# A change to a kernel

A Trainium2 kernel in raw Bass. Each change is traced through the code before it is run; then its result is given, and at the end why.

## The inputs

From the reference program:

~~~python
kernel_name = 'mk_gnn_preln_d2_gnn_r64_d02b62'
~~~

The reference program's inputs, by name, type and shape:

~~~text
x: float32 [50000, 128]
src: int32 [25000]
dst: int32 [25000]
edge_attr_128: float32 [25000, 128]
L0_gnn_W_pre: float32 [128, 256]
L0_gnn_b_pre: float32 [128]
L0_gnn_W_post: float32 [128, 1664]
L0_gnn_b_post: float32 [128]
L0_gnn_W_lin: float32 [128, 128]
L0_gnn_b_lin: float32 [128]
L1_gnn_W1: float32 [256, 256]
L1_gnn_b1: float32 [256]
L1_gnn_W2: float32 [256, 128]
L1_gnn_b2: float32 [128]
~~~

## The kernel

This version passes the check below. Parts that the changes do not touch are left out, as marked.

~~~python
import math
import concourse.bass as bass
from concourse import mybir
ALU = mybir.AluOpType
ACT = mybir.ActivationFunctionType
F32 = mybir.dt.float32
BF16 = mybir.dt.bfloat16
F32R = mybir.dt.float32r
I32 = mybir.dt.int32
P = 128
TILES = 4
CHUNK = P * TILES
LN_EPS = 1e-5
STD_EPS = 1e-5
# ... lines 15 to 17 left out
SCALERS = 3
MX, MN, ME, SD = range(AGGS)
def build(nc, x, src, dst, edge_attr, w_pre, b_pre, w_post, b_post, w_lin, b_lin, w1, b1, w2, b2, out):
    N, F = x.shape
    E = src.shape[0]
    HID = w1.shape[1]
    assert F == P and HID == 2 * P and N >= CHUNK and N < FAR
    NODE_CHUNKS = -(-N // CHUNK)
    EDGE_CHUNKS = -(-E // CHUNK)
    ROWS = 2 * EDGE_CHUNKS
# ... lines 28 to 31 left out
    LAST_EDGE_ROWS = E - (EDGE_CHUNKS - 1) * CHUNK
# ... lines 33 to 36 left out
    def sb(name, shape, dt=F32):
        return nc.alloc_sbuf_tensor(name, shape, dt)
    bank = [nc.alloc_psum_tensor(f"bank{i}", [P, CHUNK], F32) for i in range(8)]
    sems = {}
    def sem(name):
        if name not in sems:
            sems[name] = nc.alloc_semaphore(name)
        return sems[name]
    ident = sb("ident", [P, P])
    w_pre_sb = sb("w_pre_sb", [P, 2 * P])
    attr = sb("attr", [P, 4, TILES, P])
    w_post_sb = attr[:].rearrange("p s j f -> p (s j f)")[:, 0:13 * P]
# ... lines 49 to 54 stand in the diff
    w1_hi = sb("w1_hi", [P, 2, HID], F32R)
    w1_lo = sb("w1_lo", [P, 2, HID], F32R)
    w2_sb = sb("w2_sb", [P, 2, P])
    w1_attr = sb("w1_attr", [P, HID])
# ... lines 59 to 93 left out
    scale = sb("scale", [P, 2, ROWS, 2])
    nx1 = sb("nx1", [P, 2, TILES, P])
    nx1b = sb("nx1b", [P, 4, TILES, P])
# ... lines 97 to 103 stand in the diff
    nsd1 = sb("nsd1", [P, 2, TILES])
    nrs1 = sb("nrs1", [P, 2, TILES])
    nbn2 = sb("nbn2", [P, 2, TILES, 6])
    nmv2 = sb("nmv2", [P, 2, TILES, 2])
    nsd2 = sb("nsd2", [P, 2, TILES])
    nrs2 = sb("nrs2", [P, 2, TILES])
    nms2 = sb("nms2", [P, 2, TILES])
    xs = sb("xs", [P, 4, TILES, P])
    nx = xs
    xd = sb("xd", [P, 4, TILES, P])
    xdc = sb("xdc", [P, 4, TILES, P])
    nxc = xdc[:, 2:4]
    keep = sb("keep", [P, 4, CHUNK], BF16)
    reset = sb("reset", [P, 4, CHUNK], BF16)
    lift = sb("lift", [P, 4, CHUNK], BF16)
    inv = sb("inv", [P, 4, CHUNK])
    idx = sb("idx", [P, 4, 2, TILES], I32)
    stats_go = sb("stats_go", [P, 1])
    gather_go = sb("gather_go", [P, 1])
    oidx = sb("oidx", [P, 4, TILES], I32)
    amp_att = sb("amp_att", [P, 4, 2, TILES])
    bn1 = sb("bn1", [P, 2, 2 * TILES, 6])
# ... lines 126 to 138 stand in the diff
    run_min = sb("run_min", [P, 2, CHUNK])
    run_sum = sb("run_sum", [P, 2, CHUNK])
    run_sq = sb("run_sq", [P, 2, CHUNK])
    run_attr = sb("run_attr", [P, 2, CHUNK])
    mean_b = sb("mean_b", [P, CHUNK])
    mean_b2 = sb("mean_b2", [P, CHUNK])
    sq_mean = sb("sq_mean", [P, CHUNK])
    var = sb("var", [P, CHUNK])
    var_pos = sb("var_pos", [P, CHUNK])
    attr_mean = sb("attr_mean", [P, 2, CHUNK])
    part = sb("part", [P, 2, P])
    part2 = sb("part2", [P, 2, P])
    x1 = nx1
    x1b = nx1b
    bn2 = sb("bn2", [P, 2, TILES, 6])
# ... lines 154 to 158 left out
    h2t = nh2t
    h2l = nh2l
# ... lines 161 to 167 stand in the diff
    def run_passes(eng, node_step, edge_step):
        for k in range(N_LO, N_LOOP):
            node_step(k, 0)
        with eng.Fori(0, N_LOOPS) as i:
            for u in range(NU):
                node_step(N_LOOP + u, i)
        for k in range(N_LOOP + N_LOOPS * NU, N_HI):
            node_step(k, 0)
            if k - N_HI >= E_LO:
                edge_step(k - N_HI, 0)
# ... lines 178 to 184 left out
    def node(c):
        return 0 <= c < NODE_CHUNKS
    def edge(c):
        return 0 <= c < EDGE_CHUNKS
# ... lines 189 to 191 left out
    with nc.Block() as block:
        @block.sync
        def _(sp):
# ... lines 195 to 224 left out
            def node_step(k, i):
                c = k + 6
                if node(c):
                    if c >= 4:
# ... lines 229 to 235 stand in the diff
                        sp.wait_ge(sem(f"n_stored{(c - 1) % 2}"), 16 * ((c - 1) // 2 + 1))
                    sp.dma_start(node_rows(out, c, i), nout[:, c % 2]).then_inc(sem(f"n_stored{c % 2}"), 16)
            def edge_step(k, i):
                c = k + 4
                if edge(c):
# ... lines 241 to 247 left out
                    for dst_sb, row in ((keep, keep_row), (reset, reset_row), (lift, lift_row), (inv, inv_row)):
                        sp.dma_start(dst_sb[:, s, :],
                                     row[bass.ds(c * CHUNK + i * (EU * CHUNK), CHUNK)]
                                     .rearrange("(a w) -> a w", a=1).to_broadcast([P, CHUNK])).then_inc(m, 16)
                    a = sem(f"e_attr_in{s}")
                    if c < EDGE_CHUNKS - 1:
                        rows = edge_attr[bass.ds(c * CHUNK + i * (EU * CHUNK), CHUNK), :]
# ... lines 255 to 264 left out
        def _(pool):
            fixed = sem("ident_ready")
# ... lines 267 to 272 left out
            def node_step(k, i):
                c = k
                if node(c):
# ... lines 276 to 280 left out
                    pool.tensor_tensor(nx1b[:, c % 4], nx1[:, c % 2], b2_all[:], ALU.add).then_inc(sem("n_x1b"), 1)
                c = k + 2
                if node(c):
# ... lines 284 to 290 stand in the diff
                    pool.wait_ge(sem("e_mixed"), TILES * (c + 1) + TILES * EU * i)
                    if c >= 4:
                        pool.wait_ge(sem("e_out"), c - 3 + EU * i)
                    if c == 0:
                        pool.wait_ge(sem("n_out"), NODE_CHUNKS)
                    pool.tensor_tensor(x1b[:, c % 4], x1[:, c % 2], b2_all[:], ALU.add).then_inc(sem("e_x1b"), 1)
                c = k + 2
                if edge(c):
                    pool.wait_ge(sem(f"e_gathered{c % 4}"), 16 * 2 * TILES * (c // 4 + 1) + 16 * 2 * TILES * i)
                    if c == 2:
                        pool.wait_ge(sem("n_x1"), NODE_CHUNKS)
                    if c >= 4:
                        pool.wait_ge(sem("e_mixed"), TILES * (c - 3) + TILES * EU * i)
                    pool.tensor_tensor(xdc[:, c % 4], xd[:, c % 4], edge_const[:], ALU.add).then_inc(sem("e_xdc"), 1)
                    t = bass.ds(2 * c + (2 * EU) * i, 2)
                    pool.tensor_copy(amp_att[:, c % 4].rearrange("p w (r h) -> p w r h", h=2), scale[:, :, t, :]).then_inc(sem("e_scale"), 1)
# ... lines 307 to 323 left out
                        pool.wait_ge(sem("n_norm1"), NODE_CHUNKS)
# ... lines 325 to 327 left out
                        pool.wait_ge(sem("e_norm1"), c - 3 + EU * i)
                        pool.wait_ge(sem("e_norm1d"), c - 3 + EU * i)
# ... lines 330 to 355 left out
                        pool.wait_ge(sem("e_u_psum"), 2 * (c - 1) + 2 * EU * i)
# ... lines 357 to 364 left out
        def _(pe):
# ... lines 366 to 370 left out
            pe.wait_ge(sem("weights_copied"), 1)
            for b in range(13):
                mm = pe.matmul(bank[1 + b // 4][:, b % 4 * P:(b % 4 + 1) * P], w_post_sb[:, b * P:(b + 1) * P], w_lin_t[:],
# ... lines 374 to 377 left out
            pe.wait_ge(sem("comb_copied"), 1)
            pe.wait_ge(sem("lone_std_ready"), 1)
            for s in range(SCALERS):
                mm = pe.matmul(bank[6][:, 0:P], lone_std[:, s, :], comb_agg[:, SD, s, :], start=(s == 0), stop=(s == SCALERS - 1))
# ... lines 382 to 394 left out
            def node_step(k, i):
                c = k + 1
                if node(c):
                    pe.wait_ge(sem("n_norm1"), c + 1 + NU * i)
                    if c >= 1:
                        pe.wait_ge(sem("n_ht"), c + NU * i)
                    for j in range(TILES):
                        mm = pe.transpose(bank[0][:, j * P:(j + 1) * P], nh[:, c % 2, j, :], ident[:])
                    mm.then_inc(sem("n_turn1"), 1)
                c = k - 1
                if node(c):
                    pe.wait_ge(sem("n_norm2"), c + 1 + NU * i)
                    if c >= 1:
                        pe.wait_ge(sem("n_h2l"), c + NU * i)
# ... lines 409 to 415 stand in the diff
                        pe.wait_ge(sem("n_out"), c + NU * i)
                    for j in range(TILES):
                        for m in range(2):
                            mm = pe.matmul(bank[5][:, j * P:(j + 1) * P], nut[:, c % 2, m, j * P:(j + 1) * P], w2_sb[:, m, :],
                                           start=(m == 0), stop=(m == 1))
                    mm.then_inc(sem("n_out_psum"), 1)
                c = k + 1
                if node(c):
# ... lines 424 to 426 left out
                    for j in range(TILES):
# ... lines 428 to 434 stand in the diff
                        if c >= 1:
                            pe.wait_ge(sem("n_ut"), 2 * c - 1 + m + 2 * NU * i)
# ... lines 437 to 443 stand in the diff
                    pe.wait_ge(sem("n_out"), NODE_CHUNKS)
                if c == 0 and j == 1:
                    pe.wait_ge(sem("n_ut"), 2 * NODE_CHUNKS)
                if j >= 2:
                    pe.wait_ge(sem("e_mixed"), TILES * c + j - 1 + TILES * EU * i)
                elif c >= 1:
                    pe.wait_ge(sem("e_mixed"), TILES * (c - 1) + j + 3 + TILES * EU * i)
                cols = slice(j * P, (j + 1) * P)
                for a in range(AGGS):
                    if j == 0:
                        pe.wait_ge(sem(f"e_agg{a}"), c + 1 + EU * i)
# ... lines 455 to 462 stand in the diff
                    pe.wait_ge(sem("e_norm1"), c + 1 + EU * i)
                    if c == 0:
                        pe.wait_ge(sem("n_ht"), NODE_CHUNKS)
                        pe.wait_ge(sem("n_x1"), NODE_CHUNKS)
                    if c >= 3:
                        pe.wait_ge(sem("e_h2l"), c - 2 + EU * i)
                    for j in range(TILES):
                        mm = pe.transpose(bank[0][:, j * P:(j + 1) * P], hs[:, c % 2, j, :], ident[:])
                    mm.then_inc(sem("e_turned_s"), 1)
                    pe.wait_ge(sem("e_norm1d"), c + 1 + EU * i)
                    if c >= 3:
                        pe.wait_ge(sem("e_ut"), 2 * (c - 2) + 2 * EU * i)
                    for j in range(TILES):
                        mm = pe.transpose(bank[1][:, j * P:(j + 1) * P], hd[:, c % 2, j, :], ident[:])
                    mm.then_inc(sem("e_turned_d"), 1)
                c = k
                if edge(c):
                    pe.wait_ge(sem(f"e_attr_in{c % 4}"),
                               16 * (c // 4 + 1) + 16 * i + (16 if c == EDGE_CHUNKS - 1 else 0))
                    if c == 0:
                        pe.wait_ge(sem("n_h2l"), NODE_CHUNKS)
                    if c >= 1:
                        pe.wait_ge(sem("e_attr_run"), c + EU * i)
                    for j in range(TILES):
                        mm = pe.transpose(bank[2][:, j * P:(j + 1) * P], attr[:, c % 4, j, :], ident[:])
                    mm.then_inc(sem("e_turned_attr"), 1)
                    layer0(c, 0, i)
                c = k + 1
                if edge(c):
# ... lines 492 to 495 left out
                    pe.matmul(bank[3][:], ws_t[:], hst[:, c % 2, :], start=True, stop=True).then_inc(sem("e_b_psum"), 1)
# ... lines 497 to 503 stand in the diff
                    if not edge(k + 1) and c >= 1:
                        pe.wait_ge(sem("e_h2l"), c + EU * i)
                    for j in range(TILES):
                        mm = pe.transpose(bank[0][:, j * P:(j + 1) * P], h2[:, c % 2, j, :], ident[:])
                    mm.then_inc(sem("e_turned2"), 1)
                c = k
                if edge(c):
# ... lines 511 to 517 stand in the diff
                    for m, b in ((0, 7), (1, 1)):
# ... lines 519 to 529 stand in the diff
                c = k - 1
                if edge(c):
                    pe.wait_ge(sem("e_ut"), 2 * (c + 1) + 2 * EU * i)
                    for j in range(TILES):
                        for m in range(2):
                            mm = pe.matmul(bank[7][:, j * P:(j + 1) * P], ut[:, c % 2, m, j * P:(j + 1) * P], w2_sb[:, m, :],
                                           start=(m == 0), stop=(m == 1))
                    mm.then_inc(sem("e_out_psum"), 1)
# ... lines 538 to 542 left out
        def _(act):
            act.wait_ge(sem("count_ready"), 1)
            act.activation(to_turn[0:ROWS, 3, :], count[0:ROWS, :], ACT.Ln, bias=1.0).then_inc(sem("amp_ready"), 1)
            act.wait_ge(sem("eps_ready"), 1)
            def node_step(k, i):
# ... lines 548 to 551 left out
                        act.wait_ge(sem("n_rs2"), c - 1 + NU * i)
# ... lines 553 to 555 left out
                    act.wait_ge(sem("n_turn1"), c + 1 + NU * i)
# ... lines 557 to 560 left out
                if node(c):
                    act.wait_ge(sem("n_turn2"), c + 1 + NU * i)
                    if c >= 2:
                        act.wait_ge(sem("n_u_psum"), 2 * (c - 1) + 2 * NU * i)
                    act.activation(nh2t[:, c % 2, :], bank[2][:], ACT.Relu).then_inc(sem("n_h2t"), 1)
                c = k + 3
                if node(c):
                    act.wait_ge(sem("n_mv1"), c + 1 + NU * i)
                    if c >= 2:
                        act.wait_ge(sem("n_rs1"), c - 1 + NU * i)
                    act.activation(nsd1[:, c % 2, :], nmv1[:, c % 2, :, 1], ACT.Sqrt, bias=eps_col[:]).then_inc(sem("n_sd1"), 1)
                c = k
                if node(c):
                    b = c % 2
                    act.wait_ge(sem("n_ms2"), c + 1 + NU * i)
                    if c >= 2:
                        act.wait_ge(sem("n_turn2"), c - 1 + NU * i)
                    for j in range(TILES):
# ... lines 579 to 585 stand in the diff
                        if c >= 2:
                            act.wait_ge(sem("n_out_psum"), c - 1 + NU * i)
                        act.activation(nut[:, c % 2, m, :], bank[6 + m][:], ACT.Relu, bias=b1_col[:, m:m + 1]).then_inc(sem("n_ut"), 1)
            def edge_step(k, i):
                c = k - 1
                if edge(c):
# ... lines 592 to 594 left out
                    act.activation(sd2[:, c % 2, :], mv2[:, c % 2, :, 1], ACT.Sqrt, bias=eps_col[:]).then_inc(sem("e_sd2"), 1)
                c = k + 1
                if edge(c):
                    act.wait_ge(sem("e_turned_s"), c + 1 + EU * i)
                    if c == 0:
                        act.wait_ge(sem("n_y_psum"), NODE_CHUNKS)
# ... lines 601 to 605 left out
                        act.wait_ge(sem("e_layer0"), TILES * (c - 1) + TILES * EU * i)
                    act.activation(hdt[:, c % 2, :], bank[1][:], ACT.Relu).then_inc(sem("e_hdt"), 1)
                c = k - 1
                if edge(c):
# ... lines 610 to 613 left out
                    for j in range(TILES):
                        last = act.activation(h2[:, b, j, :], x1[:, b, j, :], ACT.Identity,
                                              scale=rs2[:, b, j:j + 1], bias=ms2[:, b, j:j + 1])
                    last.then_inc(sem("e_norm2"), 1)
                c = k + 2
                if edge(c):
                    act.wait_ge(sem("e_mv1"), c + 1 + EU * i)
                    if c >= 2:
                        act.wait_ge(sem("e_rs1"), c - 1 + EU * i)
                    act.activation(sd1[:, c % 2, :], mv1[:, c % 2, :, 1], ACT.Sqrt, bias=eps_col[:]).then_inc(sem("e_sd1"), 1)
# ... lines 624 to 628 left out
                    act.activation(bsq[:, c % 2, :], bank[3][:], ACT.Square).then_inc(sem("e_bsq"), 1)
# ... lines 630 to 641 stand in the diff
                    if c >= 2:
                        act.wait_ge(sem("e_u_psum"), 2 * (c - 1) + 2 * EU * i)
                    act.activation(h2t[:, c % 2, :], bank[0][:], ACT.Relu).then_inc(sem("e_h2t"), 1)
                def hidden(m, b):
                    c = k - 1
                    act.wait_ge(sem("e_u_psum"), 2 * c + m + 1 + 2 * EU * i)
                    if c >= 2:
                        act.wait_ge(sem("e_out_psum"), c - 1 + EU * i)
                    act.activation(ut[:, c % 2, m, :], bank[b][:], ACT.Relu, bias=b1_col[:, m:m + 1]).then_inc(sem("e_ut"), 1)
# ... lines 651 to 668 left out
                        act.wait_ge(sem("e_layer0"), TILES * (c - 1) + TILES * EU * i)
# ... lines 670 to 672 left out
        def _(dve):
            chain = sem("dve_setup")
            done = [0]
            def after(ins):
                ins.then_inc(chain, 1)
                done[0] += 1
                dve.wait_ge(chain, done[0])
# ... lines 680 to 683 left out
            for s, v in enumerate((1.0, log2, 1.0 / log2)):
                last = dve.memset(lone_std[:, s, :], math.sqrt(STD_EPS) * v)
            last.then_inc(sem("lone_std_ready"), 1)
            dve.wait_ge(sem("weights_turned"), 1)
            dve.tensor_copy(w_lin_t[:], bank[0][:, 0:P])
            dve.tensor_copy(wd_t[:], bank[0][:, P:2 * P])
# ... lines 690 to 696 stand in the diff
            dve.tensor_copy(comb_x[:], bank[1][:, 0:P])
            for b in range(1, 13):
# ... lines 699 to 704 stand in the diff
                last.then_inc(sem("const_ready"), 1)
            dve.wait_ge(sem("const_ready"), TILES)
            dve.wait_ge(sem("const_psum"), 2)
            for j in range(TILES):
                last = dve.tensor_tensor(lone_const[:, j, :], bank[6][:, 0:P], edge_const[:, j, :], ALU.add)
                last.then_inc(sem("const_ready"), 1)
            R = slice(0, ROWS)
# ... lines 712 to 715 left out
            after(dve.tensor_copy(dst_f[R], dst_i[R]))
            dve.tensor_scalar(to_turn[R, 1, :], dst_f[R, 1:RW + 1], float(N - 1), None, ALU.min).then_inc(sem("to_turn_ready"), 1)
            dve.tensor_tensor(first[R], dst_f[R, 1:RW + 1], dst_f[R, 0:RW], ALU.not_equal)
            after(dve.tensor_tensor(final[R], dst_f[R, 1:RW + 1], dst_f[R, 2:RW + 2], ALU.not_equal))
            dve.tensor_scalar(keep_sb[R], first[R], -1.0, 1.0, ALU.mult, ALU.add)
            dve.tensor_scalar(reset_sb[R], first[R], RESET, None, ALU.mult)
            dve.tensor_scalar(lift_sb[R], first[R], -RESET, None, ALU.mult)
# ... lines 723 to 736 left out
            dve.scalar_tensor_tensor(count[R], pos1[R], 1.0, seg_start[R], ALU.add, ALU.subtract).then_inc(sem("count_ready"), 1)
            dve.wait_ge(sem("count_ready"), 1)
            dve.reciprocal(inv_count[R], count[R]).then_inc(sem("masks_done"), 1)
            dve.wait_ge(sem("amp_ready"), 1)
            dve.reciprocal(to_turn[R, 4, :], to_turn[R, 3, :]).then_inc(sem("to_turn_ready"), 2)
            for n in range(5):
                for h in range(2):
                    dve.wait_ge(sem("turned"), 2 * n + h + 1)
                    to = index[:, n, :, h] if n < 3 else scale[:, n - 3, :, h]
                    dve.tensor_copy(to, bank[h][:, 0:ROWS]).then_inc(sem("turned_out"), 1)
            def node_step(k, i):
                if node(k + 3):
                    c, b, s = k + 3, (k + 3) % 2, (k + 3) % 4
                    dve.wait_ge(sem(f"n_in{s}"), 16 * (c // 4 + 1) + 16 * i)
                    for j in range(TILES):
                        last = dve.bn_stats(nbn1[:, b, j, :], nx[:, s, j, :])
                    last.then_inc(sem("n_bn1"), 1)
                    dve.wait_ge(sem("n_bn1"), c + 1 + NU * i)
# ... lines 755 to 763 stand in the diff
                if node(k):
                    c, b = k, k % 2
                    dve.wait_ge(sem("n_sd2"), c + 1 + NU * i)
# ... lines 767 to 799 stand in the diff
                        dve.wait_ge(sem(f"n_stored{b}"), 16 * (c // 2) + 8 * NU * i)
                    dve.tensor_tensor(nout[:, b], bank[5][:].rearrange("p (j f) -> p j f", j=TILES), nx1b[:, c % 4],
                                      ALU.add).then_inc(sem("n_out"), 1)
                if node(k + 1):
# ... lines 804 to 809 left out
                    dve.tensor_tensor(nx1[:, b], bank[1][:].rearrange("p (j f) -> p j f", j=TILES), nxc[:, b],
                                      ALU.add).then_inc(sem("n_x1"), 1)
                    dve.wait_ge(sem("n_x1"), c + 1 + NU * i)
                    for j in range(TILES):
                        last = dve.bn_stats(nbn2[:, b, j, :], nx1[:, b, j, :])
                    last.then_inc(sem("n_bn2"), 1)
                    dve.wait_ge(sem("n_bn2"), c + 1 + NU * i)
                    dve.memset(stats_go[:], 0.0)
# ... lines 818 to 842 stand in the diff
                    for n, rows in ((0, xs), (1, xd)):
                        for j in range(TILES):
# ... lines 845 to 851 stand in the diff
                        dve.wait_ge(sem("e_norm2"), c - 1 + EU * i)
                    dve.reciprocal(rs2[:, b, :], sd2[:, b, :]).then_inc(sem("e_rs2"), 1)
                    dve.wait_ge(sem("e_rs2"), c + 1 + EU * i)
                    dve.scalar_tensor_tensor(ms2[:, b, :], mv2[:, b, :, 0], -1.0, rs2[:, b, :],
                                             ALU.mult, ALU.mult).then_inc(sem("e_ms2"), 1)
                if edge(k + 2):
                    b = k % 2
# ... lines 859 to 885 stand in the diff
                        dve.wait_ge(sem("e_attr_run"), c + EU * i)
                    if c >= 2:
                        dve.wait_ge(sem("e_attr_mean"), c - 1 + EU * i)
# ... lines 889 to 940 stand in the diff
                    dve.scalar_tensor_tensor(agg[:, b, ME, :], bank[4][:], b_pre_col[:], mean_b[:],
                                             ALU.add, ALU.add).then_inc(sem(f"e_agg{ME}"), 1)
# ... lines 943 to 945 left out
                        dve.wait_ge(sem("e_var_pos"), c + EU * i)
# ... lines 947 to 961 stand in the diff
                    if c == 0:
                        for n in range(2):
                            dve.wait_ge(sem(f"n_stored{n}"), 16 * ((NODE_CHUNKS - n + 1) // 2))
                    if c >= 2:
# ... lines 966 to 973 stand in the diff
            run_passes(dve, node_step, edge_step)
# ... lines 975 to 990 left out
~~~

## The check

Each version is built for the chip and then run in the instruction-level simulator with its race detector on. The run must end, and the outputs must be finite and agree with the reference within bounds. A version can fail by a data race, a semaphore race, a deadlock, NaN or inf, wrong values, a read of memory that it has not written, or a refusal by the build. The simulator fills memory that was never written with NaN and refuses most reads of bytes that still belong to an earlier tile.

## Change 1, to the kernel above

~~~diff
--- before.py
+++ after.py
@@ -49,6 +49,10 @@
     w_lin_sb = sb("w_lin_sb", [P, P])
     w_lin_t = sb("w_lin_t", [P, P])
     wd_t = sb("wd_t", [P, P])
+    wd_hi = sb("wd_hi", [P, P], F32R)
+    wd_lo = sb("wd_lo", [P, P], F32R)
+    comb_x_hi = sb("comb_x_hi", [P, P], F32R)
+    comb_x_lo = sb("comb_x_lo", [P, P], F32R)
     ws_t = sb("ws_t", [P, P])
     comb_x = sb("comb_x", [P, P])
     comb_agg = sb("comb_agg", [P, AGGS, SCALERS, P])
@@ -97,7 +101,7 @@
     nh2 = sb("nh2", [P, 2, TILES, P])
     nh2t = sb("nh2t", [P, 2, CHUNK], F32R)
     nut = sb("nut", [P, 2, 2, CHUNK])
-    nh2l = sb("nh2l", [P, CHUNK], F32R)
+    nh2l = sb("nh2l", [P, 2, CHUNK], F32R)
     nout = sb("nout", [P, 2, TILES, P])
     nbn1 = sb("nbn1", [P, 2, TILES, 6])
     nmv1 = sb("nmv1", [P, 2, TILES, 2])
@@ -126,13 +130,14 @@
     mv1 = sb("mv1", [P, 2, 2 * TILES, 2])
     sd1 = sb("sd1", [P, 2, 2 * TILES])
     rs1 = sb("rs1", [P, 2, 2 * TILES])
-    ms1 = sb("ms1", [P, 2, TILES])
+    ms1 = sb("ms1", [P, 2, 2 * TILES])
     hs = sb("hs", [P, 2, TILES, P])
     nh = hs
     hd = sb("hd", [P, 2, TILES, P])
     hst = sb("hst", [P, 2, CHUNK])
     nht = hst
-    hdt = sb("hdt", [P, 2, CHUNK])
+    hdt = sb("hdt", [P, 2, CHUNK], F32R)
+    hdl = sb("hdl", [P, 2, CHUNK], F32R)
     bsq = sb("bsq", [P, 2, CHUNK])
     run_max = sb("run_max", [P, 2, CHUNK])
     w1_sb = run_max[:].rearrange("p b (k h) -> p (b k) h", h=HID)[:, 0:2, :]
@@ -161,7 +166,7 @@
     ut = nut
     eout = nout
     NU, EU = 4, 4
-    N_LO, N_HI, N_LOOP = -6, NODE_CHUNKS + 2, 6
+    N_LO, N_HI, N_LOOP = -6, NODE_CHUNKS + 3, 6
     N_LOOPS = (NODE_CHUNKS - 7 - N_LOOP) // NU
     E_LO, E_HI, E_LOOP = -4, EDGE_CHUNKS + 2, 4
     E_LOOPS = (EDGE_CHUNKS - 5 - E_LOOP) // EU
@@ -229,7 +234,7 @@
                         sp.wait_ge(sem("n_norm1"), c - 3 + NU * i)
                         sp.wait_ge(sem("n_xc"), c - 3 + NU * i)
                     sp.dma_start(nx[:, c % 4], node_rows(x, c, i)).then_inc(sem(f"n_in{c % 4}"), 16)
-                c = k - 2
+                c = k - 3
                 if node(c):
                     sp.wait_ge(sem("n_out"), c + 1 + NU * i)
                     if c == NODE_CHUNKS - 1:
@@ -284,7 +289,14 @@
                     pool.wait_ge(sem(f"n_in{c % 4}"), 16 * (c // 4 + 1) + 16 * i)
                     if c >= 2:
                         pool.wait_ge(sem("n_x1"), c - 1 + NU * i)
+                    pool.wait_ge(sem("n_rs1"), c + 1 + NU * i)
+                    if c >= 2:
+                        pool.wait_ge(sem("n_turn1"), c - 1 + NU * i)
                     pool.tensor_tensor(nxc[:, c % 2], nx[:, c % 4], lone_const[:], ALU.add).then_inc(sem("n_xc"), 1)
+                    for j in range(TILES):
+                        last = pool.tensor_scalar(nh[:, c % 2, j, :], nx[:, c % 4, j, :], nmv1[:, c % 2, j, 0:1],
+                                                  nrs1[:, c % 2, j:j + 1], ALU.subtract, ALU.mult)
+                    last.then_inc(sem("n_norm1"), 1)
             def edge_step(k, i):
                 c = k - 1
                 if edge(c):
@@ -409,7 +421,7 @@
                     for j in range(TILES):
                         mm = pe.transpose(bank[2][:, j * P:(j + 1) * P], nh2[:, c % 2, j, :], ident[:])
                     mm.then_inc(sem("n_turn2"), 1)
-                c = k - 2
+                c = k - 3
                 if node(c):
                     pe.wait_ge(sem("n_ut"), 2 * (c + 1) + 2 * NU * i)
                     if c >= 1:
@@ -428,7 +440,7 @@
                         mm = pe.matmul(bank[1][:, j * P:(j + 1) * P], nht[:, c % 2, j * P:(j + 1) * P], comb_x[:],
                                        start=True, stop=True)
                     mm.then_inc(sem("n_y_psum"), 1)
-                c = k - 1
+                c = k - 2
                 if node(c):
                     pe.wait_ge(sem("n_h2l"), c + 1 + NU * i)
                     for m in range(2):
@@ -437,7 +449,7 @@
                         cols = slice(m * P, (m + 1) * P)
                         pe.matmul(bank[6 + m][:], w1_lo[:, 0, cols], nh2t[:, c % 2, :], start=True, stop=False)
                         pe.matmul(bank[6 + m][:], w1_hi[:, 0, cols], nh2t[:, c % 2, :], start=False, stop=False)
-                        pe.matmul(bank[6 + m][:], w1_hi[:, 0, cols], nh2l[:], start=False, stop=True).then_inc(sem("n_u_psum"), 1)
+                        pe.matmul(bank[6 + m][:], w1_hi[:, 0, cols], nh2l[:, c % 2, :], start=False, stop=True).then_inc(sem("n_u_psum"), 1)
             def layer0(c, j, i):
                 acc = bank[5 + j % 2]
                 if c == 0 and j == 0:
@@ -455,8 +467,10 @@
                     pe.matmul(acc[:, 0:SCALERS * P], agg[:, c % 2, a, cols],
                               comb_agg[:, a].rearrange("p s f -> p (s f)"), start=(a == 0), stop=False,
                               skip_group_check=True)
-                pe.matmul(acc[:, 0:P], hdt[:, c % 2, cols], comb_x[:], start=False, stop=True,
-                          skip_group_check=True).then_inc(sem("e_layer0"), 1)
+                for h, w in ((hdt, comb_x_lo), (hdl, comb_x_hi), (hdt, comb_x_hi)):
+                    mm = pe.matmul(acc[:, 0:P], h[:, c % 2, cols], w[:], start=False, stop=(w is comb_x_hi and h is hdt),
+                                   skip_group_check=True)
+                mm.then_inc(sem("e_layer0"), 1)
             def edge_step(k, i):
                 c = k + 1
                 if edge(c):
@@ -497,7 +511,10 @@
                     pe.wait_ge(sem("e_hdt"), c + 1 + EU * i)
                     if c >= 1:
                         pe.wait_ge(sem(f"e_agg{ME}"), c + EU * i)
-                    pe.matmul(bank[4][:], wd_t[:], hdt[:, c % 2, :], start=True, stop=True).then_inc(sem("e_a_psum"), 1)
+                    pe.matmul(bank[4][:], wd_lo[:], hdt[:, c % 2, :], start=True, stop=False)
+                    pe.matmul(bank[4][:], wd_hi[:], hdt[:, c % 2, :], start=False, stop=False)
+                    pe.wait_ge(sem("e_hdl"), c + 1 + EU * i)
+                    pe.matmul(bank[4][:], wd_hi[:], hdl[:, c % 2, :], start=False, stop=True).then_inc(sem("e_a_psum"), 1)
                 c = k - 1
                 if edge(c):
                     pe.wait_ge(sem("e_norm2"), c + 1 + EU * i)
@@ -511,7 +528,7 @@
                     layer0(c, 1, i)
                 c = k - 1
                 if edge(c):
-                    pe.wait_ge(sem("e_h2l"), c + 1 + EU * i)
+                    pe.wait_ge(sem("e_h2t"), c + 1 + EU * i)
                     pe.wait_ge(sem("e_attr_mean"), c + 1 + EU * i)
                     if c >= 1:
                         pe.wait_ge(sem("e_out"), c + EU * i)
@@ -519,11 +536,13 @@
                         if c >= 1:
                             pe.wait_ge(sem("e_ut"), 2 * c - 1 + m + 2 * EU * i)
                         cols = slice(m * P, (m + 1) * P)
-                        pe.matmul(bank[b][:], w1_lo[:, 0, cols], h2t[:, c % 2, :], start=True, stop=False)
+                        pe.matmul(bank[b][:], w1_attr[:, cols], attr_mean[:, c % 2, :], start=True, stop=False)
+                        pe.matmul(bank[b][:], w1_lo[:, 0, cols], h2t[:, c % 2, :], start=False, stop=False)
                         pe.matmul(bank[b][:], w1_hi[:, 0, cols], h2t[:, c % 2, :], start=False, stop=False)
-                        pe.matmul(bank[b][:], w1_hi[:, 0, cols], h2l[:], start=False, stop=False)
-                        pe.matmul(bank[b][:], w1_attr[:, cols], attr_mean[:, c % 2, :],
-                                  start=False, stop=True).then_inc(sem("e_u_psum"), 1)
+                        if m == 0:
+                            pe.wait_ge(sem("e_h2l"), c + 1 + EU * i)
+                        pe.matmul(bank[b][:], w1_hi[:, 0, cols], h2l[:, c % 2, :], start=False,
+                                  stop=True).then_inc(sem("e_u_psum"), 1)
                 c = k
                 if edge(c):
                     layer0(c, 2, i)
@@ -579,7 +598,7 @@
                         last = act.activation(nh2[:, b, j, :], nx1[:, b, j, :], ACT.Identity,
                                               scale=nrs2[:, b, j:j + 1], bias=nms2[:, b, j:j + 1])
                     last.then_inc(sem("n_norm2"), 1)
-                c = k - 1
+                c = k - 2
                 if node(c):
                     for m in range(2):
                         act.wait_ge(sem("n_u_psum"), 2 * c + m + 1 + 2 * NU * i)
@@ -630,12 +649,16 @@
                 c = k + 2
                 if edge(c):
                     act.wait_ge(sem("e_ms1"), c + 1 + EU * i)
+                    if c == 0:
+                        act.wait_ge(sem("n_turn1"), NODE_CHUNKS)
                     if c >= 2:
                         act.wait_ge(sem("e_turned_d"), c - 1 + EU * i)
-                    for j in range(TILES):
-                        last = act.activation(hd[:, c % 2, j, :], xd[:, c % 4, j, :], ACT.Identity,
-                                              scale=rs1[:, c % 2, TILES + j:TILES + j + 1], bias=ms1[:, c % 2, j:j + 1])
-                    last.then_inc(sem("e_norm1d"), 1)
+                    for n, h, rows in ((0, hs, xs), (1, hd, xd)):
+                        for j in range(TILES):
+                            t = n * TILES + j
+                            last = act.activation(h[:, c % 2, j, :], rows[:, c % 4, j, :], ACT.Identity,
+                                                  scale=rs1[:, c % 2, t:t + 1], bias=ms1[:, c % 2, t:t + 1])
+                        last.then_inc(sem("e_norm1" if n == 0 else "e_norm1d"), 1)
                 c = k - 1
                 if edge(c):
                     act.wait_ge(sem("e_turned2"), c + 1 + EU * i)
@@ -690,7 +713,10 @@
             dve.tensor_copy(ws_t[:], bank[0][:, 2 * P:3 * P]).then_inc(sem("weights_copied"), 1)
             dve.wait_ge(sem("weights_in"), 16 * 13)
             dve.tensor_copy(w1_attr[:], w1_sb[:, 1, :])
+            dve.wait_ge(sem("weights_copied"), 1)
+            dve.tensor_copy(wd_hi[:], wd_t[:])
             after(dve.tensor_copy(w1_hi[:], w1_sb))
+            dve.tensor_tensor(wd_lo[:], wd_t[:], wd_hi[:], ALU.subtract)
             dve.tensor_tensor(w1_lo[:], w1_sb, w1_hi[:], ALU.subtract).then_inc(sem("w1_split"), 1)
             dve.tensor_copy(b_post_wide[:], b_post_col[:].to_broadcast([P, P])).then_inc(sem("b_post_ready"), 1)
             dve.wait_ge(sem("comb_ready"), 1)
@@ -699,6 +725,9 @@
                 s, a = (b - 1) // AGGS, (b - 1) % AGGS
                 last = dve.tensor_copy(comb_agg[:, a, s, :], bank[1 + b // 4][:, b % 4 * P:(b % 4 + 1) * P])
             last.then_inc(sem("comb_copied"), 1)
+            dve.wait_ge(sem("comb_copied"), 1)
+            after(dve.tensor_copy(comb_x_hi[:], comb_x[:]))
+            dve.tensor_tensor(comb_x_lo[:], comb_x[:], comb_x_hi[:], ALU.subtract)
             dve.wait_ge(sem("const_psum"), 1)
             for j in range(TILES):
                 last = dve.tensor_tensor(edge_const[:, j, :], bank[5][:, 0:P], b_lin_all[:], ALU.add)
@@ -755,9 +784,14 @@
                 if node(k + 2):
                     c, b = k + 2, k % 2
                     dve.wait_ge(sem("n_sd1"), c + 1 + NU * i)
+                    if c >= 2:
+                        dve.wait_ge(sem("n_norm1"), c - 1 + NU * i)
                     dve.reciprocal(nrs1[:, b, :], nsd1[:, b, :]).then_inc(sem("n_rs1"), 1)
                 if node(k + 3):
                     c, b = k + 3, (k + 3) % 2
+                    if c >= 2:
+                        dve.wait_ge(sem("n_norm1"), c - 1 + NU * i)
+                        dve.memset(stats_go[:], 0.0)
                     for j in range(TILES):
                         last = dve.bn_aggr(nmv1[:, b, j, :], nbn1[:, b, j, :])
                     last.then_inc(sem("n_mv1"), 1)
@@ -767,33 +801,20 @@
                     if c >= 2:
                         dve.wait_ge(sem("n_norm2"), c - 1 + NU * i)
                     dve.reciprocal(nrs2[:, b, :], nsd2[:, b, :]).then_inc(sem("n_rs2"), 1)
-                if node(k + 2):
-                    c, b, s = k + 2, k % 2, (k + 2) % 4
-                    dve.wait_ge(sem("n_rs1"), c + 1 + NU * i)
-                    if c >= 2:
-                        dve.wait_ge(sem("n_turn1"), c - 1 + NU * i)
-                    for j in range(TILES):
-                        last = dve.tensor_scalar(nh[:, b, j, :], nx[:, s, j, :], nmv1[:, b, j, 0:1], nrs1[:, b, j:j + 1],
-                                                 ALU.subtract, ALU.mult)
-                        if j == 0 and node(k):
-                            dve.wait_ge(sem("n_rs2"), k + 1 + NU * i)
-                            dve.scalar_tensor_tensor(nms2[:, b, :], nmv2[:, b, :, 0], -1.0, nrs2[:, b, :],
-                                                     ALU.mult, ALU.mult).then_inc(sem("n_ms2"), 1)
-                    last.then_inc(sem("n_norm1"), 1)
-                elif node(k):
+                if node(k):
                     b = k % 2
-                    dve.wait_ge(sem("n_rs2"), k + 1)
+                    dve.wait_ge(sem("n_rs2"), k + 1 + NU * i)
                     dve.scalar_tensor_tensor(nms2[:, b, :], nmv2[:, b, :, 0], -1.0, nrs2[:, b, :],
                                              ALU.mult, ALU.mult).then_inc(sem("n_ms2"), 1)
                 if node(k - 1):
                     c = k - 1
                     dve.wait_ge(sem("n_h2t"), c + 1 + NU * i)
-                    if c >= 1:
-                        dve.wait_ge(sem("n_u_psum"), 2 * c + 2 * NU * i)
-                    dve.scalar_tensor_tensor(nh2l[:], bank[2][:], 0.0, nh2t[:, c % 2, :],
+                    if c >= 2:
+                        dve.wait_ge(sem("n_u_psum"), 2 * (c - 1) + 2 * NU * i)
+                    dve.scalar_tensor_tensor(nh2l[:, c % 2, :], bank[2][:], 0.0, nh2t[:, c % 2, :],
                                              ALU.max, ALU.subtract).then_inc(sem("n_h2l"), 1)
-                if node(k - 2):
-                    c, b = k - 2, k % 2
+                if node(k - 3):
+                    c, b = k - 3, (k - 3) % 2
                     dve.wait_ge(sem("n_out_psum"), c + 1 + NU * i)
                     dve.wait_ge(sem("n_x1b"), c + 1 + NU * i)
                     if c >= 2:
@@ -818,25 +839,28 @@
                     for j in range(TILES):
                         last = dve.bn_aggr(nmv2[:, b, j, :], nbn2[:, b, j, :])
                     last.then_inc(sem("n_mv2"), 1)
-            def mix(c, j, i):
-                b = c % 2
+            def mix_amp(c, j, i):
                 acc = bank[5 + j % 2]
                 dve.wait_ge(sem("e_layer0"), TILES * c + j + 1 + TILES * EU * i)
                 if j == 0:
                     dve.wait_ge(sem("e_xdc"), c + 1 + EU * i)
                     dve.wait_ge(sem("e_scale"), c + 1 + EU * i)
-                    if c >= 2:
-                        dve.wait_ge(sem("e_x1b"), c - 1 + EU * i)
-                        dve.wait_ge(sem("e_norm2"), c - 1 + EU * i)
-                dve.scalar_tensor_tensor(part[:, j % 2, :], acc[:, P:2 * P], amp_att[:, c % 4, 0, j:j + 1], xdc[:, c % 4, j, :],
-                                         ALU.mult, ALU.add).then_inc(sem("e_part"), 1)
+                dve.scalar_tensor_tensor(part[:, j % 2, :], acc[:, P:2 * P], amp_att[:, c % 4, 0, j:j + 1],
+                                         xdc[:, c % 4, j, :], ALU.mult, ALU.add).then_inc(sem("e_part"), 1)
+            def mix_att(c, j, i):
+                acc = bank[5 + j % 2]
                 dve.wait_ge(sem("e_part"), TILES * c + j + 1 + TILES * EU * i)
-                dve.scalar_tensor_tensor(part2[:, j % 2, :], acc[:, 2 * P:3 * P], amp_att[:, c % 4, 1, j:j + 1], part[:, j % 2, :],
-                                         ALU.mult, ALU.add).then_inc(sem("e_part2"), 1)
+                dve.scalar_tensor_tensor(part2[:, j % 2, :], acc[:, 2 * P:3 * P], amp_att[:, c % 4, 1, j:j + 1],
+                                         part[:, j % 2, :], ALU.mult, ALU.add).then_inc(sem("e_part2"), 1)
+            def mix_plain(c, j, i):
+                acc = bank[5 + j % 2]
                 dve.wait_ge(sem("e_part2"), TILES * c + j + 1 + TILES * EU * i)
-                ins = dve.tensor_tensor(x1[:, b, j, :], acc[:, 0:P], part2[:, j % 2, :], ALU.add)
-                ins.then_inc(sem("e_mixed"), 1)
+                if j == 0 and c >= 2:
+                    dve.wait_ge(sem("e_x1b"), c - 1 + EU * i)
+                    dve.wait_ge(sem("e_norm2"), c - 1 + EU * i)
+                dve.tensor_tensor(x1[:, c % 2, j, :], acc[:, 0:P], part2[:, j % 2, :], ALU.add).then_inc(sem("e_mixed"), 1)
             def edge_step(k, i):
+                have, ahead, behind = edge(k), edge(k + 1), edge(k - 1)
                 if edge(k + 2):
                     c, b, s = k + 2, k % 2, (k + 2) % 4
                     dve.wait_ge(sem(f"e_gathered{s}"), 16 * 2 * TILES * (c // 4 + 1) + 16 * 2 * TILES * i)
@@ -845,7 +869,7 @@
                             last = dve.bn_stats(bn1[:, b, n * TILES + j, :], rows[:, s, j, :])
                     last.then_inc(sem("e_bn1"), 1)
                     dve.wait_ge(sem("e_bn1"), c + 1 + EU * i)
-                if edge(k - 1):
+                if behind:
                     c, b = k - 1, (k - 1) % 2
                     dve.wait_ge(sem("e_sd2"), c + 1 + EU * i)
                     if c >= 2:
@@ -859,27 +883,13 @@
                     for j in range(2 * TILES):
                         last = dve.bn_aggr(mv1[:, b, j, :], bn1[:, b, j, :])
                     last.then_inc(sem("e_mv1"), 1)
-                c = k + 2
-                if edge(c):
-                    b, s = c % 2, c % 4
-                    dve.wait_ge(sem("e_sd1"), c + 1 + EU * i)
-                    if c >= 2:
-                        dve.wait_ge(sem("e_norm1d"), c - 1 + EU * i)
-                    dve.reciprocal(rs1[:, b, :], sd1[:, b, :]).then_inc(sem("e_rs1"), 1)
-                    dve.wait_ge(sem("e_rs1"), c + 1 + EU * i)
-                    dve.scalar_tensor_tensor(ms1[:, b, :], mv1[:, b, TILES:, 0], -1.0, rs1[:, b, TILES:],
-                                             ALU.mult, ALU.mult).then_inc(sem("e_ms1"), 1)
-                    if c == 0:
-                        dve.wait_ge(sem("n_turn1"), NODE_CHUNKS)
-                    if c >= 2:
-                        dve.wait_ge(sem("e_turned_s"), c - 1 + EU * i)
-                    for j in range(TILES):
-                        last = dve.tensor_scalar(hs[:, b, j, :], xs[:, s, j, :], mv1[:, b, j, 0:1], rs1[:, b, j:j + 1],
-                                                 ALU.subtract, ALU.mult)
-                    last.then_inc(sem("e_norm1"), 1)
-                c = k
-                if edge(c):
-                    b, s = c % 2, c % 4
+                if ahead:
+                    c, b = k + 1, (k + 1) % 2
+                    dve.wait_ge(sem("e_hdt"), c + 1 + EU * i)
+                    dve.scalar_tensor_tensor(hdl[:, b, :], bank[1][:], 0.0, hdt[:, b, :],
+                                             ALU.max, ALU.subtract).then_inc(sem("e_hdl"), 1)
+                if have:
+                    c, b, s = k, k % 2, k % 4
                     dve.wait_ge(sem(f"e_masks_in{s}"), 64 * (c // 4 + 1) + 64 * i)
                     dve.wait_ge(sem("e_turned_attr"), c + 1 + EU * i)
                     if c >= 1:
@@ -889,52 +899,66 @@
                     before = run_attr[:, 1 - b, CHUNK - 1:CHUNK] if c else 0.0
                     dve.tensor_tensor_scan(run_attr[:, b, :], keep[:, s, :], bank[2][:], before,
                                            ALU.mult, ALU.add).then_inc(sem("e_attr_run"), 1)
-                c = k + 1
-                if edge(c):
-                    b, s = c % 2, c % 4
+                    mix_amp(c, 0, i)
+                if edge(k + 2):
+                    c, b = k + 2, k % 2
+                    dve.wait_ge(sem("e_sd1"), c + 1 + EU * i)
+                    if c >= 2:
+                        dve.wait_ge(sem("e_norm1d"), c - 1 + EU * i)
+                    dve.reciprocal(rs1[:, b, :], sd1[:, b, :]).then_inc(sem("e_rs1"), 1)
+                if have:
+                    mix_att(k, 0, i)
+                if edge(k + 2):
+                    dve.wait_ge(sem("e_rs1"), c + 1 + EU * i)
+                    dve.scalar_tensor_tensor(ms1[:, b, :], mv1[:, b, :, 0], -1.0, rs1[:, b, :],
+                                             ALU.mult, ALU.mult).then_inc(sem("e_ms1"), 1)
+                if have:
+                    mix_plain(k, 0, i)
+                c, b, s = k + 1, (k + 1) % 2, (k + 1) % 4
+                end = slice(CHUNK - 1, CHUNK)
+                if ahead:
                     dve.wait_ge(sem("e_bsq"), c + 1 + EU * i)
                     dve.wait_ge(sem(f"e_masks_in{s}"), 64 * (c // 4 + 1) + 64 * i)
                     if c:
                         dve.wait_ge(sem("e_sqsum"), c + EU * i)
-                    end = slice(CHUNK - 1, CHUNK)
                     dve.tensor_tensor_scan(run_max[:, b, :], reset[:, s, :], bank[3][:],
                                            run_max[:, 1 - b, end] if c else 0.0, ALU.add, ALU.max).then_inc(sem("e_max"), 1)
                     dve.tensor_tensor_scan(run_min[:, b, :], lift[:, s, :], bank[3][:],
                                            run_min[:, 1 - b, end] if c else 0.0, ALU.add, ALU.min).then_inc(sem("e_min"), 1)
-                if edge(k - 1):
-                    c = k - 1
-                    dve.wait_ge(sem("e_h2t"), c + 1 + EU * i)
-                    if c >= 1:
-                        dve.wait_ge(sem("e_u_psum"), 2 * c + 2 * EU * i)
-                    dve.scalar_tensor_tensor(h2l[:], bank[0][:], 0.0, h2t[:, c % 2, :],
-                                             ALU.max, ALU.subtract).then_inc(sem("e_h2l"), 1)
-                c = k + 1
-                if edge(k):
-                    mix(k, 0, i)
-                if edge(c):
                     dve.tensor_tensor_scan(run_sum[:, b, :], keep[:, s, :], bank[3][:],
                                            run_sum[:, 1 - b, end] if c else 0.0, ALU.mult, ALU.add).then_inc(sem("e_sum"), 1)
+                if behind:
+                    p = k - 1
+                    dve.wait_ge(sem("e_h2t"), p + 1 + EU * i)
+                    if p >= 2:
+                        dve.wait_ge(sem("e_u_psum"), 2 * (p - 1) + 2 * EU * i)
+                    dve.scalar_tensor_tensor(h2l[:, p % 2, :], bank[0][:], 0.0, h2t[:, p % 2, :],
+                                             ALU.max, ALU.subtract).then_inc(sem("e_h2l"), 1)
+                if ahead:
                     dve.tensor_tensor_scan(run_sq[:, b, :], keep[:, s, :], bsq[:, b, :],
                                            run_sq[:, 1 - b, end] if c else 0.0, ALU.mult, ALU.add).then_inc(sem("e_sqsum"), 1)
-                if edge(k):
-                    mix(k, 1, i)
-                if edge(c):
-                    dve.wait_ge(sem("e_a_psum"), c + 1 + EU * i)
                     dve.wait_ge(sem("e_sum"), c + 1 + EU * i)
-                    dve.wait_ge(sem("e_max"), c + 1 + EU * i)
-                    dve.wait_ge(sem("e_min"), c + 1 + EU * i)
-                    if c >= 2:
-                        dve.wait_ge(sem("e_layer0"), TILES * (c - 1) + TILES * EU * i)
                     if c >= 1:
                         dve.wait_ge(sem("e_mean_b2"), c + EU * i)
                     dve.tensor_tensor(mean_b[:], run_sum[:, b, :], inv[:, s, :], ALU.mult).then_inc(sem("e_mean_b"), 1)
+                if have:
+                    mix_amp(k, 1, i)
+                if ahead:
+                    dve.wait_ge(sem("e_a_psum"), c + 1 + EU * i)
+                    dve.wait_ge(sem("e_max"), c + 1 + EU * i)
+                    if c >= 2:
+                        dve.wait_ge(sem("e_layer0"), TILES * (c - 1) + TILES * EU * i)
                     dve.scalar_tensor_tensor(agg[:, b, MX, :], bank[4][:], b_pre_col[:], run_max[:, b, :],
                                              ALU.add, ALU.add).then_inc(sem(f"e_agg{MX}"), 1)
+                if have:
+                    mix_att(k, 1, i)
+                if ahead:
+                    dve.wait_ge(sem("e_min"), c + 1 + EU * i)
                     dve.scalar_tensor_tensor(agg[:, b, MN, :], bank[4][:], b_pre_col[:], run_min[:, b, :],
                                              ALU.add, ALU.add).then_inc(sem(f"e_agg{MN}"), 1)
-                if edge(k):
-                    mix(k, 2, i)
-                if edge(c):
+                if have:
+                    mix_plain(k, 1, i)
+                if ahead:
                     dve.wait_ge(sem("e_sqsum"), c + 1 + EU * i)
                     dve.tensor_tensor(sq_mean[:], run_sq[:, b, :], inv[:, s, :], ALU.mult).then_inc(sem("e_sq_mean"), 1)
                     dve.wait_ge(sem("e_mean_b"), c + 1 + EU * i)
@@ -947,15 +971,11 @@
                     dve.tensor_tensor(var[:], sq_mean[:], mean_b2[:], ALU.subtract).then_inc(sem("e_var"), 1)
                     dve.wait_ge(sem("e_var"), c + 1 + EU * i)
                     dve.wait_ge(sem(f"e_agg{ME}"), c + 1 + EU * i)
-                if edge(k):
-                    c, b = k, k % 2
-                    mix(c, 3, i)
-                    dve.wait_ge(sem("e_mixed"), TILES * (c + 1) + TILES * EU * i)
-                    for j in range(TILES):
-                        last = dve.bn_stats(bn2[:, b, j, :], x1[:, b, j, :])
-                    last.then_inc(sem("e_bn2"), 1)
-                    dve.wait_ge(sem("e_bn2"), c + 1 + EU * i)
-                if edge(k - 1):
+                if have:
+                    mix_amp(k, 2, i)
+                    mix_att(k, 2, i)
+                    mix_plain(k, 2, i)
+                if behind:
                     c, b = k - 1, (k - 1) % 2
                     dve.wait_ge(sem("e_out_psum"), c + 1 + EU * i)
                     dve.wait_ge(sem("e_x1b"), c + 1 + EU * i)
@@ -966,8 +986,17 @@
                         dve.wait_ge(sem(f"e_scattered{(c - 2) % 4}"), 16 * TILES * ((c - 2) // 4 + 1) + 16 * TILES * i)
                     dve.tensor_tensor(eout[:, b], bank[7][:].rearrange("p (j f) -> p j f", j=TILES), x1b[:, c % 4],
                                       ALU.add).then_inc(sem("e_out"), 1)
-                if edge(k):
-                    b = k % 2
+                if have:
+                    c, b = k, k % 2
+                    mix_amp(c, 3, i)
+                    mix_att(c, 3, i)
+                    mix_plain(c, 3, i)
+                    dve.wait_ge(sem("e_mixed"), TILES * (c + 1) + TILES * EU * i)
+                    for j in range(TILES):
+                        last = dve.bn_stats(bn2[:, b, j, :], x1[:, b, j, :])
+                    last.then_inc(sem("e_bn2"), 1)
+                    dve.wait_ge(sem("e_bn2"), c + 1 + EU * i)
+                    dve.memset(stats_go[:], 0.0)
                     for j in range(TILES):
                         last = dve.bn_aggr(mv2[:, b, j, :], bn2[:, b, j, :])
                     last.then_inc(sem("e_mv2"), 1)
~~~

### Trace

1. The hunks, in order.
 - New F32R `wd_hi/lo`, `comb_x_hi/lo`.
 - `nh2l` gets two slots.
 - `ms1` is doubled; `hdt` becomes F32R; `hdl` is new.
 - `N_HI` becomes NODE_CHUNKS+3. The store moves to `k-3`.
 - Pool takes `nh`/`n_norm1` from DVE.
 - PE node out moves to `k-3` (bank 5), and u to `k-2` (banks 6, 7).
 - `layer0` gets three F32R matmuls (banks 5, 6). Bank 4 gets a split product with `e_hdl`.
 - PE edge u is reordered (banks 7, 1). ACT node ut moves to `k-2`.
 - ACT takes `hs`/`e_norm1`.
 - DVE setup gains the splits. DVE node waits are moved; DVE `mix` is cut in three and the edge step reordered.

2. Setup splits. `wd_hi` is copied after `wait_ge(sem("weights_copied"), 1)`, which the later `ws_t` copy raises, so `wd_t` is complete. `after(w1_hi)` follows `wd_hi` on the same engine, so `wd_lo` reads a finished `wd_hi`. `comb_x_hi` waits on `comb_copied`, and `comb_x_lo` sits behind `after`. PE reads `comb_x_lo` only after `e_hdl`, raised by a later DVE instruction. Written before read.

3. Node skew bounds. The last chunk N-1 goes out at k=N+2, and `range(..., N_HI)` ends at N+2. The Fori's last k is at most N-8; `k+6` stays under N-1 and `k-3` starts at 3, so every `c >= 2` guard is constant. The edge overlap starts at k=N-1, after the loop. Store and output both use `k-3`, and `b=(k-3)%2` equals `c % 2`.

4. Pool `nh`. Can it overwrite or read too early? It waits `n_rs1` c+1, which follows sd1 and mv1, so `nmv1` and `nrs1` are ready; `n_turn1` c-1 covers chunk c-2 of `nh`. In return, DVE waits `n_norm1` c-1 before `nrs1` and before `bn_aggr` into `nmv1`. Chunk 2: DVE at k=-1 wants n_norm1>=1, raised by pool at k=-2 from rs1 chunk 0. Chunk 3 at k=0 wants 2, raised by pool at k=-1. Middle k: DVE wants chunk k+1 from pool step k-1, which needs rs1(k+1) and turn1(k-1), both of earlier steps, and x1 of k-1. No cycle. SP's load waits `n_norm1` c-3, and norm1 follows bn_stats through rs1, so the moved reader is covered.

5. Node u/h2l. `nh2l[c%2]` waits n_u_psum 2(c-1), covering chunk c-2. At step k that is k-3, done by PE at k-1. Bank 2 is rewritten for k-1 after `n_h2l` chunk k-2. ut(k-2) waits out of k-4, PE step k-1. Out(k-3) waits ut from ACT step k-1. `nx1b` has four slots: written at k, read at k+3, rewritten at k+4. The exact pool wait there is left out, but four slots span the longer life.

6. Node-to-edge hand-over. `hs` aliases `nh`: ACT c=0 waits n_turn1 == NODE_CHUNKS, which PE raises only after reading what pool wrote. `x1` aliases `nx1`: DVE has passed n_x1b and n_out_psum of the last chunk at node step N+2, before mix of edge 0. `h2l` slots 0 and 1: that same n_out_psum follows the last u. `nout`: both `n_stored` waits stand at c==0. Bank 5 waits n_out, bank 6 waits n_ut.

7. ACT `hs`. The `e_turned_s` wait went with the DVE block. Does anything guard `hs[c%2]`? ACT waits `e_turned_d` c-1, and PE issues the `hs` transposes before the `hd` ones. The Trainium skill states that matmuls complete in program order, so turned_d implies turned_s. `rs1` and `ms1` are rewritten after `e_norm1d` c-1, raised after both normalisations. Shapes are all eight wide.

8. `hdl` and bank 1. DVE reads bank 1 after `e_hdt`, so ACT is finished with it; the page "PSUM" makes two engines in one bank × quadrant a collision. The next writers of bank 1 are PE u m=1 in the same step and the next `hd` transposes. PE waits `e_hdl` c+1 inside the bank 4 product, ahead of both. `hdl[b]` reuse: ACT's `hdt` waited e_layer0 4(c-1), and DVE's wait on `e_hdt` inherits it. `layer0` of chunk c runs a step later than that e_hdl wait. Its stop flag is true only for the third pair; agg with a=0 has start over 384 columns.

9. Edge u. The attr product now has start=True and the `h2l` product stop=True; `e_h2l` is awaited at m==0 before the first use, and m==1 inherits it. `h2l[p%2]` waits u of p-2. Bank 0's next transposes wait e_h2l c-2: at k=2, c=3, value 1, chunk 0. Good.

10. DVE edge order at step k, as a deadlock question. hdl needs hdt(k+1), from turned_d(k+1), from ACT norm1(k+1) at step k-1. mix_amp 0 needs layer0(k,0), which needs e_mixed 4(k-1)+3 and aggs of the previous step. sd1(k+2) stands on ACT after norm2(k-1), fed by ms2 issued earlier; bsq follows; norm1(k+2) needs ms1, which DVE issues before waiting bsq. h2t(k-1) stands after norm1 on ACT and needs turned2, which PE issues after the e_hdl wait. DVE's `e_h2l` precedes amp 1. PE layer0 1 needs e_mixed 4k, then u, then layer0 2 needs 4k+1, given by plain 0. Output needs e_ut only, and DVE's part before mix 3 needs no later DVE work. No cycle in the printed lines; some pool and ACT lines are left out.

11. Variables and hazards. `c` in the second `edge(k + 2)` block is still k+2; `behind` uses `p`, so c, b, s stay k+1 through the ahead blocks. `mean_b` is earlier but waits e_sum and e_mean_b2. MN drops its e_layer0 wait, but MX just before it on DVE holds it. First trip k=-1: ahead only, with 0.0 carries. Last k=EDGE_CHUNKS: behind only.

12. Space grows by about 8 KiB (2 for weights, 2 `nh2l`, 4 `hdl`); the total cannot be formed. F32R writes and DVE reads of F32R follow the `nh2t` shape and are ordinary 4-byte operands. GpSimd's new op touches SBUF only. The Trainium skill does not say anything against a 128-column F32R matmul.

13. Weighing. No printed line leaves an access unordered or a count unreachable. The riskiest new access is DVE's read of bank 1 for `hdl`, closed by PE's `wait_ge(sem("e_hdl"), c + 1 + EU * i)` before bank 1 is rewritten. The remaining doubt is left-out lines and space. The forecast is that the version passes.

Verdict before the run: it passes the check (chance of passing: 77 in 100).

### Result

The version passed the check.

## Why change 1 passed

A near version failed with a data race:

~~~text
RaceCondition: Single-core race (core 0)
READ(wd_t) without proper synchronization with prior op WRITE(wd_t) which is DVE instruction #8, but this READ is only synchronized with DVE instructions through #0.
Prior Instruction I-4734 : DVE TensorCopy out=[dt.float32@wd_t_set:[[128, 128], [1, 128]]] in=[dt.float32@bank0_set+128:[[512, 128], [1, 128]]] 
Current Instruction I-4738 : DVE TensorCopy out=[dt.float32r@wd_hi_set:[[128, 128], [1, 128]]] in=[dt.float32@wd_t_set:[[128, 128], [1, 128]]] 
~~~

From that version to this one:

~~~diff
--- before.py
+++ after.py
@@ -290,9 +290,8 @@
                     if c >= 2:
                         pool.wait_ge(sem("n_x1"), c - 1 + NU * i)
+                    pool.wait_ge(sem("n_rs1"), c + 1 + NU * i)
+                    if c >= 2:
+                        pool.wait_ge(sem("n_turn1"), c - 1 + NU * i)
                     pool.tensor_tensor(nxc[:, c % 2], nx[:, c % 4], lone_const[:], ALU.add).then_inc(sem("n_xc"), 1)
-                    pool.wait_ge(fixed, 1)
-                    pool.wait_ge(sem("n_rs1"), c + 1 + NU * i)
-                    if c >= 2:
-                        pool.wait_ge(sem("n_turn1"), c - 1 + NU * i)
                     for j in range(TILES):
                         last = pool.tensor_scalar(nh[:, c % 2, j, :], nx[:, c % 4, j, :], nmv1[:, c % 2, j, 0:1],
@@ -715,4 +714,5 @@
             dve.wait_ge(sem("weights_in"), 16 * 13)
             dve.tensor_copy(w1_attr[:], w1_sb[:, 1, :])
+            dve.wait_ge(sem("weights_copied"), 1)
             dve.tensor_copy(wd_hi[:], wd_t[:])
             after(dve.tensor_copy(w1_hi[:], w1_sb))
@@ -726,4 +726,5 @@
                 last = dve.tensor_copy(comb_agg[:, a, s, :], bank[1 + b // 4][:, b % 4 * P:(b % 4 + 1) * P])
             last.then_inc(sem("comb_copied"), 1)
+            dve.wait_ge(sem("comb_copied"), 1)
             after(dve.tensor_copy(comb_x_hi[:], comb_x[:]))
             dve.tensor_tensor(comb_x_lo[:], comb_x[:], comb_x_hi[:], ALU.subtract)
~~~

The weakest place is the new DVE read of bytes that DVE has just written. `wd_hi` is copied from `wd_t`, which before the change no DVE line in the diff read.

What keeps it right is `dve.wait_ge(sem("weights_copied"), 1)`. The `ws_t` copy raises that semaphore after the `wd_t` copy on the same queue.

The near version lacks this wait. Its message names WRITE(`wd_t`), DVE instruction #8 (I-4734), and READ(`wd_t`) by I-4738, "only synchronized with DVE instructions through #0". The waits before it, such as `weights_in`, do not cover the copy.

The rule is the message's: issue order on DVE does not order a read after a write. The skill page on VectorE agrees, since it measured stale same-engine reads and says the DRAIN does not make them safe.

`comb_x_hi` has the same shape. The `comb_copied` wait closes it, because the increment sits on the last `comb_agg` copy, after `comb_x`. That race alone was not run.

The other risk is `hdl` reading bank 1. PE waits `e_hdl` at `c + 1` before its next write there.

On a chip. No chip run of this version is shown, and a pass in the simulator leaves that open.

The trace in hindsight. The forecast was right. Step 2 decided it: it named both waits, and the near run confirms the need for the first.

Step 11 is false twice. "MN drops its e_layer0 wait": MN had none of its own; one wait stood before `mean_b` and now stands before MX, so `mean_b` lost it. "First trip k=-1: ahead only": at k=-1 `edge(k + 2)` is edge 1, so that block also runs, and it already ran at k=-2 for edge 0.

Step 5 left the pool wait on `nx1b` open and step 10 some pool and ACT lines; the pass settles both, and the space total, for the simulator and build only.

To carry over. When a change adds a vector instruction that reads what an earlier vector instruction wrote, look between them for an explicit drain, or for a semaphore wait that the write, or a later compute instruction on that queue, raises, or for a wait on another engine's increment that inherits such a wait.
